# A change to a kernel

A Trainium2 kernel in Tile for eight cores. Each change is traced through the code before it is run; then its result is given, and at the end why.

## The inputs

From the reference program:

~~~python
kernel_name = 'mk_adj_preln_d4_adj_r2_d3ea9e'
~~~

The reference program's inputs, by name, type and shape, before any split over the cores:

~~~text
x: bfloat16 [8, 1024, 256]
adj: bfloat16 [8, 1024, 1024]
L0_gnn_Wq_w: bfloat16 [256, 256]
L0_gnn_Wq_b: bfloat16 [256]
L0_gnn_Wk_w: bfloat16 [256, 256]
L0_gnn_Wk_b: bfloat16 [256]
L0_gnn_Wv_w: bfloat16 [256, 256]
L0_gnn_Wv_b: bfloat16 [256]
L1_gnn_w: bfloat16 [256, 256]
L2_gnn_W: bfloat16 [256, 512]
L3_gnn_Wv: bfloat16 [256, 256]
L3_gnn_bv: bfloat16 [256]
L3_gnn_aw: bfloat16 [512, 1]
L3_gnn_ab: bfloat16 [1]
L3_gnn_Wk: bfloat16 [3, 256, 256]
L3_gnn_bk: bfloat16 [3, 256]
~~~

## The kernel

This version passes the check below.

~~~python
from concourse import mybir
from concourse.masks import make_identity
from concourse.libnrt import (
    PhysicalAddress,
    get_dma_mask_from_physical,
    logical_to_physical_core_id,
)
BF = mybir.dt.bfloat16
F32 = mybir.dt.float32
ALU = mybir.AluOpType
ACT = mybir.ActivationFunctionType
P = 128
NC = 8
D = 256
LN_EPS = 1e-5
SHARD = ("core_a", "core_b", "hbm")
def input_shard_spec():
    return {"x": (SHARD, None, None), "adj": (SHARD, None, None)}
def kernel(tc, ins, outs):
    nc = tc.nc
    out = outs[0]
    x, adj = ins["x"], ins["adj"]
    with (
        tc.sbuf_pool(name="sb", bufs=1) as sb,
        tc.sbuf_pool(name="wk", bufs=3) as wk,
        tc.psum_pool(name="ps", bufs=1) as ps,
        nc.allow_low_precision("bf16 matmul operands"),
        nc.allow_non_contiguous_dma("bias columns"),
    ):
        def mmtile(name):
            return ps.tile([P, 512], F32, name=name, tag="mm", bufs=4)
        def mmtile_bf(name):
            return ps.tile([P, 1024], BF, name=name, tag="mm", bufs=4)
        def acctile(name, w=512):
            return ps.tile([P, w], F32, name=name, tag="acc", bufs=4)
        V, S, G, T, SY = nc.vector, nc.scalar, nc.gpsimd, nc.tensor, nc.sync
        S.preload_act_table_set("natural_log_exp_and_others")
        order = tc.manual_schedule()
        order.__enter__()
        xin = [sb.tile([P, 2, D], BF, name=f"xin{g}") for g in range(4)]
        xr = x[0].rearrange("(c p) d -> p c d", p=P)
        wq = sb.tile([P, 2, D], BF, name="wq")
        wkk = sb.tile([P, 2, D], BF, name="wkk")
        bkc = sb.tile([P, 2], BF, name="bkc")
        bqc = sb.tile([P, 2], BF, name="bqc")
        adjn = [sb.tile([P, 1024], BF, name=f"adjn{c}") for c in range(NC)]
        wv = sb.tile([P, 2, D], BF, name="wv")
        bvb = sb.tile([P, D], BF, name="bvb")
        for g in range(2):
            SY.dma_start(out=xin[g][:], in_=xr[:, 2 * g:2 * g + 2, :])
        S.dma_start(out=wq[:], in_=ins["L0_gnn_Wq_w"][:].rearrange("(o p) d -> p o d", p=P))
        S.dma_start(out=wkk[:], in_=ins["L0_gnn_Wk_w"][:].rearrange("(o p) d -> p o d", p=P))
        for g in range(2, 4):
            SY.dma_start(out=xin[g][:], in_=xr[:, 2 * g:2 * g + 2, :])
        SY.dma_start(out=bqc[:], in_=ins["L0_gnn_Wq_b"][:].rearrange("(o p) -> p o", p=P))
        SY.dma_start(out=bkc[:], in_=ins["L0_gnn_Wk_b"][:].rearrange("(o p) -> p o", p=P))
        for c in range(4):
            SY.dma_start(out=adjn[c][:], in_=adj[0, c * P:(c + 1) * P, :])
        SY.dma_start(out=wv[:], in_=ins["L0_gnn_Wv_w"][:].rearrange("(o p) d -> p o d", p=P))
        SY.dma_start(out=bvb[:], in_=ins["L0_gnn_Wv_b"][:].unsqueeze(0).to_broadcast([P, D]))
        for c in range(4, NC):
            SY.dma_start(out=adjn[c][:], in_=adj[0, c * P:(c + 1) * P, :])
        ident = sb.tile([P, P], BF, name="ident")
        make_identity(nc, ident[:])
        w1 = sb.tile([P, 2, D], BF, name="w1")
        SY.dma_start(out=w1[:], in_=ins["L1_gnn_w"][:].rearrange("(f p) o -> p f o", p=P))
        w2 = sb.tile([P, 2, 512], BF, name="w2")
        SY.dma_start(out=w2[:], in_=ins["L2_gnn_W"][:].rearrange("(o p) f -> p o f", p=P))
        wk3 = sb.tile([P, 3, 2, D], BF, name="wk3")
        SY.dma_start(out=wk3[:].rearrange("p k f o -> p (k f) o"), in_=ins["L3_gnn_Wk"][:].rearrange("k (f p) o -> p (k f) o", p=P))
        u = sb.tile([P, 2, 2], F32, name="u")
        ub = sb.tile([P, 2], F32, name="ub")
        ubs = sb.tile([P, 4], F32, name="ubs")
        usf = sb.tile([P, 2, 3], F32, name="usf")
        ush = sb.tile([P, 2, 3], BF, name="ush")
        usl = sb.tile([P, 2, 3], BF, name="usl")
        ubh = sb.tile([P, 3], BF, name="ubh")
        ubl = sb.tile([P, 3], BF, name="ubl")
        u2b = sb.tile([P, 2, P], BF, name="u2b")
        bks = sb.tile([P, D], F32, name="bks")
        wv3 = sb.tile([P, 2, D], BF, name="wv3")
        awb = sb.tile([P, 512], BF, name="awb")
        bv3b = sb.tile([P, D], BF, name="bv3b")
        abb = sb.tile([P, 1], BF, name="abb")
        bk3 = sb.tile([P, 3, D], BF, name="bk3")
        G.dma_start(out=wv3[:], in_=ins["L3_gnn_Wv"][:].rearrange("(f p) o -> p f o", p=P))
        G.dma_start(out=awb[:], in_=ins["L3_gnn_aw"][:, :].rearrange("a b -> b a").to_broadcast([P, 512]))
        G.dma_start(out=bv3b[:], in_=ins["L3_gnn_bv"][:].unsqueeze(0).to_broadcast([P, D]))
        G.dma_start(out=abb[:], in_=ins["L3_gnn_ab"][:].unsqueeze(0).to_broadcast([P, 1]))
        for k in range(3):
            G.dma_start(out=bk3[:, k], in_=ins["L3_gnn_bk"][k:k + 1].to_broadcast([P, D]))
        epsc = sb.tile([P, 1], F32, name="epsc")
        V.memset(epsc[:], LN_EPS)
        ones = sb.tile([P, P], BF, name="ones")
        V.memset(ones[:], 1.0)
        vaug = sb.tile([P, NC, 257], BF, name="vaug")
        V.memset(vaug[:, :, 256:257], 1.0)
        g2 = sb.tile([P, NC, 257], BF, name="g2")
        V.memset(g2[:, :, 256:257], 1.0)
        wtile = sb.tile([P, 512], BF, name="wtile")
        V.memset(wtile[:], 1.0)
        def stats(xa, c0, tag):
            st = wk.tile([P, 2, 6], F32, name=f"st{tag}", tag="st")
            mv = wk.tile([P, 2, 2], F32, name=f"mv{tag}", tag="mv")
            for k in range(2):
                V.bn_stats(out=st[:, k, :], in_=xa[:, c0 + k, :])
            for k in range(2):
                V.bn_aggr(out=mv[:, k, :], in_=st[:, k, :])
            return mv
        def rsqrt(mv, tag):
            rstd = wk.tile([P, 2], F32, name=f"rstd{tag}", tag="rstd")
            lnv = wk.tile([P, 2], F32, name=f"lnv{tag}", tag="lnv")
            S.activation(out=lnv[:], in_=mv[:, :, 1], func=ACT.Ln, bias=epsc[:], scale=1.0)
            S.activation(out=rstd[:], in_=lnv[:], func=ACT.Exp, scale=-0.5)
            return rstd
        def norm(xa, c0, h, tag, dve=False):
            mv = stats(xa, c0, tag)
            yield
            nm = wk.tile([P, 2], F32, name=f"nm{tag}", tag="nm")
            G.tensor_scalar(out=nm[:], in0=mv[:, :, 0], scalar1=-1.0, scalar2=None, op0=ALU.mult)
            rstd = rsqrt(mv, tag)
            nmr = wk.tile([P, 2], F32, name=f"nmr{tag}", tag="nmr")
            G.tensor_tensor(out=nmr[:], in0=nm[:], in1=rstd[:], op=ALU.mult)
            yield
            if dve:
                V.tensor_scalar(out=h[:, c0 + 1, :], in0=xa[:, c0 + 1, :], scalar1=mv[:, 1, 0:1], scalar2=rstd[:, 1:2], op0=ALU.subtract, op1=ALU.mult)
            for k in range(1 if dve else 2):
                S.activation(out=h[:, c0 + k, :], in_=xa[:, c0 + k, :], func=ACT.Relu, bias=nmr[:, k:k + 1], scale=rstd[:, k:k + 1])
            yield
        h0 = sb.tile([P, NC, D], BF, name="h0", tag="h", bufs=2)
        h0T = [sb.tile([P, 2, 512], BF, name=f"h0T{g}", tag=f"hT{g}", bufs=2) for g in range(2)]
        def norm0(c0):
            g, b = c0 // 2, 0
            mv = stats(xin[g], b, f"a{c0}")
            rstd = rsqrt(mv, f"a{c0}")
            return lambda: [V.tensor_scalar(out=h0[:, c0 + k, :], in0=xin[g][:, b + k, :], scalar1=mv[:, k, 0:1], scalar2=rstd[:, k:k + 1], op0=ALU.subtract, op1=ALU.mult) for k in range(2)]
        def tr(h, c0, n, name):
            pt = mmtile_bf(name)
            for d in range(2):
                for k in range(n):
                    T.transpose(out=pt[:, (d * n + k) * P:(d * n + k + 1) * P], in_=h[:, c0 + k, d * P:(d + 1) * P], identity=ident[:])
            return pt[:, 0:2 * n * P].rearrange("p (d n) -> p d n", d=2)
        mt = sb.tile([P, 2, D], BF, name="mt")
        qk = sb.tile([P, 2], BF, name="qk")
        wvt = sb.tile([P, 2, D], BF, name="wvt")
        kb = sb.tile([P, 2], F32, name="kb")
        kpT = sb.tile([P, 2, 1024], BF, name="kpT")
        tk = sb.tile([P, NC], F32, name="tk")
        x0b = sb.tile([P, NC, D], F32, name="x0b", tag="xa")
        x1 = sb.tile([P, NC, D], F32, name="x1", tag="xb")
        h1 = sb.tile([P, NC, D], BF, name="h1", tag="h", bufs=2)
        adjT = [[sb.tile([P, 2, 512], BF, name=f"adjT{half}_{q}") for q in range(4)] for half in range(2)]
        def aT(mc, half):
            return adjT[half][mc // 2][:, mc % 2, :]
        def tr_adj(half, q, eng, acc=False):
            pa = ps.tile([P, 1024], BF, name=f"pa{half}{q}", tag="acc", bufs=4) if acc else mmtile_bf(f"pa{half}{q}")
            for m in range(2):
                mc = 2 * q + m
                for k in range(4):
                    T.transpose(out=pa[:, m * 512 + k * P:m * 512 + (k + 1) * P], in_=adjn[half * 4 + k][:, mc * P:(mc + 1) * P], identity=ident[:])
            src = pa[:].rearrange("p (m n) -> p m n", m=2)
            if eng == "v":
                V.tensor_copy(out=adjT[half][q][:], in_=src)
            else:
                S.copy(out=adjT[half][q][:], in_=src)
        def kprime(half, eng, between=None):
            pkp = {}
            for i in range(2):
                pkp[i] = mmtile(f"pkp{half}{i}")
                for d in range(2):
                    T.matmul(pkp[i][:], lhsT=mt[:, d, i * P:(i + 1) * P], rhs=h0T[half][:, d, :], start=(d == 0), stop=(d == 1))
            if between:
                between()
            for i in range(2):
                dst = kpT[:, i, half * 512:(half + 1) * 512]
                if eng[i] == "v":
                    V.tensor_scalar(out=dst, in0=pkp[i][:], scalar1=kb[:, i:i + 1], scalar2=None, op0=ALU.add)
                else:
                    S.activation(out=dst, in_=pkp[i][:], func=ACT.Identity, bias=kb[:, i:i + 1], scale=1.0)
        def keybias(half):
            pq = mmtile(f"pq{half}")
            for c in range(4):
                for d in range(2):
                    cc = half * 4 + c
                    T.matmul(pq[:, c:c + 1], lhsT=h0T[half][:, d, c * P:(c + 1) * P], rhs=qk[:, d:d + 1], start=(d == 0), stop=(d == 1))
            V.tensor_copy(out=tk[:, half * 4:half * 4 + 4], in_=pq[:, 0:4])
        def values(pr, eng):
            pv = mmtile(f"pv{pr}")
            for k in range(2):
                c = 2 * pr + k
                for d in range(2):
                    T.matmul(pv[:, k * 256:(k + 1) * 256], lhsT=h0T[c // 4][:, d, (c % 4) * P:(c % 4 + 1) * P], rhs=wvt[:, d, :], start=(d == 0), stop=(d == 1))
            src = pv[:].rearrange("p (c d) -> p c d", c=2)
            if eng == "v":
                V.tensor_copy(out=vaug[:, 2 * pr:2 * pr + 2, 0:256], in_=src)
            else:
                S.copy(out=vaug[:, 2 * pr:2 * pr + 2, 0:256], in_=src)
        deg = sb.tile([P, NC], F32, name="deg")
        part1 = sb.tile([P, 512], F32, name="part1")
        part2 = sb.tile([P, NC, D], F32, name="part2")
        def deg_g(c):
            G.tensor_tensor(out=part1[:], in0=adjn[c][:, 0:512], in1=adjn[c][:, 512:1024], op=ALU.add)
            G.tensor_tensor(out=part2[:, c, :], in0=part1[:, 0:256], in1=part1[:, 256:512], op=ALU.add)
        rdeg = sb.tile([P, NC], F32, name="rdeg")
        rdb = sb.tile([P, 1024], F32, name="rdb")
        dg = [sb.tile([P, P], BF, name=f"dg{c}") for c in range(NC)]
        prd = {}
        def degs(half):
            sl = slice(4 * half, 4 * half + 4)
            V.tensor_reduce(out=deg[:, sl], in_=part2[:, sl, :], op=ALU.add, axis=mybir.AxisListType.X)
            V.tensor_scalar(out=rdeg[:, sl], in0=deg[:, sl], scalar1=1e-6, scalar2=None, op0=ALU.max)
            V.reciprocal(out=rdeg[:, sl], in_=rdeg[:, sl])
        def diag(c, eng):
            if eng == "g":
                G.tensor_scalar(out=dg[c][:], in0=ident[:], scalar1=rdeg[:, c:c + 1], scalar2=None, op0=ALU.mult)
            else:
                S.activation(out=dg[c][:], in_=ident[:], func=ACT.Copy, scale=rdeg[:, c:c + 1])
        def degb_mm(half):
            prd[half] = mmtile(f"prd{half}")
            for k in range(4):
                T.matmul(prd[half][:, k * P:(k + 1) * P], lhsT=ones[:], rhs=dg[4 * half + k][:], start=True, stop=True)
        def degb_ev(half):
            V.tensor_copy(out=rdb[:, half * 512:(half + 1) * 512], in_=prd[half][:])
        wT = {}
        po = {}
        def score(half, k):
            pst = mmtile(f"ps{half}{k}")
            for d in range(2):
                T.matmul(pst[:], lhsT=kpT[:, d, k * P:(k + 1) * P], rhs=h0T[half][:, d, :], start=(d == 0), stop=(d == 1))
            ex = wk.tile([P, 512], BF, name=f"ex{half}{k}", tag="ex")
            S.activation(out=ex[:], in_=pst[:], func=ACT.Exp, bias=tk[:, k:k + 1], scale=1.0)
            w = wk.tile([P, 512], BF, name=f"w{half}{k}", tag="w", bufs=6)
            V.tensor_tensor(out=w[:], in0=ex[:], in1=aT(k, half), op=ALU.mult)
            wT[half, k] = w
        def pv_mm(half, i, k):
            if (half, i) not in po:
                po[half, i] = acctile(f"po{half}{i}", 257)
            T.matmul(po[half, i][:], lhsT=wT[half, k][:, i * P:(i + 1) * P], rhs=vaug[:, k, :], start=(k == 0), stop=(k == NC - 1))
        def pv(half, k):
            for i in range(4):
                pv_mm(half, i, k)
        rs0 = {}
        def epi0a(half, i):
            c = half * 4 + i
            rs0[c] = wk.tile([P, 1], F32, name=f"rs{c}", tag="rs", bufs=4)
            V.reciprocal(out=rs0[c][:], in_=po[half, i][:, 256:257])
        def epi0b(half, i):
            c = half * 4 + i
            V.scalar_tensor_tensor(out=x1[:, c, :], in0=po[half, i][:, 0:256], scalar=rs0[c][:], in1=x0b[:, c, :], op0=ALU.mult, op1=ALU.add)
        upr = [sb.tile([P, D], BF, name=f"upr{i}") for i in range(6)]
        def uprod(i):
            src, a = ((wv3[:, 0, :], wv3[:, 1, :], bv3b[:])[i // 2], i % 2)
            dst = ub[:, a:a + 1] if i >= 4 else u[:, i // 2, a:a + 1]
            V.scalar_tensor_tensor(out=upr[i][:], in0=src, scalar=1.0, in1=awb[:, a * 256:(a + 1) * 256], op0=ALU.mult, op1=ALU.mult, accum_out=dst)
        def ufin():
            V.tensor_tensor(out=ub[:, 1:2], in0=ub[:, 1:2], in1=abb[:], op=ALU.add)
            V.tensor_copy(out=ubs[:, 0:1], in_=ub[:, 0:1])
            V.tensor_scalar(out=ubs[:, 1:2], in0=ub[:, 0:1], scalar1=0.2, scalar2=None, op0=ALU.mult)
            V.tensor_copy(out=usf[:, :, 0], in_=u[:, :, 0])
            V.tensor_scalar(out=usf[:, :, 1], in0=u[:, :, 0], scalar1=0.2, scalar2=None, op0=ALU.mult)
            V.tensor_scalar(out=usf[:, :, 2], in0=u[:, :, 1], scalar1=-0.2, scalar2=None, op0=ALU.mult)
            V.tensor_scalar(out=ubs[:, 2:3], in0=ub[:, 1:2], scalar1=-0.2, scalar2=-27.631021, op0=ALU.mult, op1=ALU.add)
            V.tensor_scalar(out=ubs[:, 3:4], in0=ub[:, 1:2], scalar1=0.8, scalar2=None, op0=ALU.mult)
            V.tensor_copy(out=ush[:], in_=usf[:])
            V.tensor_copy(out=ubh[:], in_=ubs[:, 0:3])
            V.tensor_tensor(out=usl[:], in0=usf[:], in1=ush[:], op=ALU.subtract)
            V.tensor_tensor(out=ubl[:], in0=ubs[:, 0:3], in1=ubh[:], op=ALU.subtract)
            for f in range(2):
                V.tensor_scalar(out=u2b[:, f, :], in0=ones[:], scalar1=u[:, f, 1:2], scalar2=None, op0=ALU.mult)
        def h0_tr(half):
            pts = [ps.tile([P, 1024], BF, name=f"pt{half}{d}", tag="acc" if half == 0 else "mm", bufs=4) for d in range(2)]
            for d in range(2):
                for k in range(4):
                    T.transpose(out=pts[d][:, k * P:(k + 1) * P], in_=h0[:, 4 * half + k, d * P:(d + 1) * P], identity=ident[:])
            V.tensor_scalar(out=h0T[half][:, 0, :], in0=pts[0][:, 0:512], scalar1=0.0, scalar2=None, op0=ALU.max)
            S.activation(out=h0T[half][:, 1, :], in_=pts[1][:, 0:512], func=ACT.Relu)
        n0, n2 = norm0(0), norm0(2)
        warm = mmtile("warm")
        for i in range(9):
            T.matmul(warm[:], lhsT=ones[:], rhs=wtile[:], start=True, stop=True)
        for i in range(2):
            pm = mmtile(f"pm{i}")
            for o in range(2):
                T.matmul(pm[:, 0:256], lhsT=wkk[:, o, i * P:(i + 1) * P], rhs=wq[:, o, :], start=(o == 0), stop=(o == 1))
            S.copy(out=mt[:, i, :], in_=pm[:, 0:256])
        pk = mmtile("pk")
        def biascols():
            for i in range(2):
                for o in range(2):
                    T.matmul(pk[:, i:i + 1], lhsT=wq[:, o, i * P:(i + 1) * P], rhs=bkc[:, o:o + 1], start=(o == 0), stop=(o == 1))
                for o in range(2):
                    T.matmul(pk[:, 2 + i:3 + i], lhsT=wkk[:, o, i * P:(i + 1) * P], rhs=bqc[:, o:o + 1], start=(o == 0), stop=(o == 1))
            S.copy(out=kb[:], in_=pk[:, 0:2])
            S.copy(out=qk[:], in_=pk[:, 2:4])
        n0()
        n2()
        h0_tr(0)
        n4 = norm0(4)
        n6 = norm0(6)
        biascols()
        kprime(0, "sv")
        n4()
        n6()
        tr_adj(0, 0, "v", acc=True)
        keybias(0)
        score(0, 0)
        tr_adj(0, 1, "v", acc=True)
        score(0, 1)
        pvw = mmtile_bf("pvw")
        for o in range(2):
            for d in range(2):
                T.transpose(out=pvw[:, d * 256 + o * P:d * 256 + (o + 1) * P], in_=wv[:, o, d * P:(d + 1) * P], identity=ident[:])
        S.copy(out=wvt[:], in_=pvw[:, 0:512].rearrange("p (d o) -> p d o", d=2))
        h0_tr(1)
        score(0, 2)
        for c in range(NC):
            G.tensor_tensor(out=x0b[:, c, :], in0=xin[c // 2][:, c % 2, :], in1=bvb[:], op=ALU.add)
        G.tensor_tensor(out=bks[:], in0=bk3[:, 0, :], in1=bk3[:, 1, :], op=ALU.add)
        G.tensor_tensor(out=bks[:], in0=bks[:], in1=bk3[:, 2, :], op=ALU.add)
        values(0, "v")
        tr_adj(0, 2, "s", acc=True)
        kprime(1, "vs")
        values(1, "v")
        score(0, 3)
        for c in range(NC):
            deg_g(c)
        pv(0, 0)
        keybias(1)
        tr_adj(0, 3, "v")
        pv(0, 1)
        score(0, 4)
        values(2, "v")
        pv(0, 2)
        score(0, 5)
        uprod(0)
        uprod(1)
        pv(0, 3)
        values(3, "s")
        score(0, 6)
        uprod(2)
        uprod(3)
        pv(0, 4)
        score(0, 7)
        uprod(4)
        uprod(5)
        tr_adj(1, 0, "s")
        score(1, 0)
        def last(half):
            for i in range(4):
                for k in range(5, NC):
                    pv_mm(half, i, k)
                epi0a(half, i)
                if i:
                    epi0b(half, i - 1)
                if half and i == 2:
                    next(nb4)
            epi0b(half, 3)
        last(0)
        tr_adj(1, 1, "s")
        score(1, 1)
        score(1, 2)
        tr_adj(1, 2, "v")
        pv(1, 0)
        nb0 = norm(x1, 0, h1, "b0")
        nb2 = norm(x1, 2, h1, "b2")
        nb4 = norm(x1, 4, h1, "b4")
        nb6 = norm(x1, 6, h1, "b6")
        next(nb0)
        pv(1, 1)
        score(1, 3)
        next(nb0)
        pv(1, 2)
        tr_adj(1, 3, "v")
        score(1, 4)
        next(nb2)
        pv(1, 3)
        score(1, 5)
        next(nb0)
        pv(1, 4)
        score(1, 6)
        score(1, 7)
        next(nb2)
        next(nb2)
        w2t = sb.tile([P, 4, D], BF, name="w2t")
        pw2 = mmtile_bf("pw2")
        for f in range(4):
            for o in range(2):
                T.transpose(out=pw2[:, f * 256 + o * P:f * 256 + (o + 1) * P], in_=w2[:, o, f * P:(f + 1) * P], identity=ident[:])
        last(1)
        next(nb4)
        next(nb6)
        next(nb4)
        next(nb6)
        next(nb6)
        S.copy(out=w2t[:], in_=pw2[:].rearrange("p (f o) -> p f o", f=4))
        def agg(acc, h, half, mcs):
            for mc in mcs:
                for f in range(2):
                    T.matmul(acc[half][f][:], lhsT=h[:, mc, f * P:(f + 1) * P], rhs=aT(mc, half), start=(mc == 0), stop=(mc == NC - 1))
        x2 = sb.tile([P, NC, D], F32, name="x2", tag="xa")
        h2 = sb.tile([P, NC, D], BF, name="h2", tag="h", bufs=2)
        acc = [[acctile(f"ag1{half}{f}") for f in range(2)] for half in range(2)]
        ags = {}
        def ev1(half, eng="ss"):
            ag = wk.tile([P, 2, 512], BF, name=f"ag1s{half}", tag="ag", bufs=2)
            for f in range(2):
                (S.copy if eng[f] == "s" else V.tensor_copy)(out=ag[:, f, :], in_=acc[half][f][:])
            ags[half] = ag
        nn = {}
        def out1(half, pr):
            ag = ags[half]
            pw = mmtile(f"pw1{half}{pr}")
            for k in range(2):
                for f in range(2):
                    T.matmul(pw[:, k * 256:(k + 1) * 256], lhsT=ag[:, f, (2 * pr + k) * P:(2 * pr + k + 1) * P], rhs=w1[:, f, :], start=(f == 0), stop=(f == 1))
            c0 = half * 4 + pr * 2
            V.tensor_tensor(out=x2[:, c0:c0 + 2, :], in0=pw[:].rearrange("p (c d) -> p c d", c=2), in1=x1[:, c0:c0 + 2, :], op=ALU.add)
            nn[c0] = norm(x2, c0, h2, f"c{c0}")
            next(nn[c0])
        agg(acc, h1, 0, range(0, 4))
        agg(acc, h1, 1, range(0, 4))
        degs(0)
        degs(1)
        for c in range(4):
            diag(c, "g")
        agg(acc, h1, 0, range(4, 8))
        ev1(0, "sv")
        for c in range(4, 8):
            diag(c, "s")
        agg(acc, h1, 1, range(4, 6))
        out1(0, 0)
        out1(0, 1)
        agg(acc, h1, 1, range(6, 8))
        ev1(1, "ss")
        next(nn[0])
        next(nn[0])
        degb_mm(0)
        degb_mm(1)
        out1(1, 0)
        next(nn[2])
        next(nn[2])
        out1(1, 1)
        x3 = sb.tile([P, NC, D], F32, name="x3", tag="xb")
        h3 = sb.tile([P, NC, D], BF, name="h3", tag="h", bufs=2)
        h2T = [sb.tile([P, 2, 512], BF, name=f"h2T{g}", tag=f"hT{g}", bufs=2) for g in range(2)]
        acc = [[acctile(f"ag2{half}{f}") for f in range(2)] for half in range(2)]
        pw = {}
        def ev2(half):
            ag = wk.tile([P, 2, 512], BF, name=f"ag2s{half}", tag="ag", bufs=2)
            for f in range(2):
                V.tensor_tensor(out=ag[:, f, :], in0=acc[half][f][:], in1=rdb[:, half * 512:(half + 1) * 512], op=ALU.mult)
            ags[half] = ag
        def self2(p):
            pw[p] = mmtile(f"pw2{p}")
            for k in range(2):
                cc = 2 * p + k
                for f in range(2):
                    T.matmul(pw[p][:, k * 256:(k + 1) * 256], lhsT=h2T[cc // 4][:, f, (cc % 4) * P:(cc % 4 + 1) * P], rhs=w2t[:, f, :], start=(k == 0 and f == 0), stop=False, skip_group_check=True)
        def out2(p):
            for k in range(2):
                i = 2 * (p % 2) + k
                for f in range(2):
                    T.matmul(pw[p][:, k * 256:(k + 1) * 256], lhsT=ags[p // 2][:, f, i * P:(i + 1) * P], rhs=w2t[:, 2 + f, :], start=False, stop=(f == 1), skip_group_check=True)
            c0 = 2 * p
            V.scalar_tensor_tensor(out=x3[:, c0:c0 + 2, :], in0=pw[p][:].rearrange("p (c d) -> p c d", c=2), scalar=0.0, in1=x2[:, c0:c0 + 2, :], op0=ALU.max, op1=ALU.add)
            nn[c0] = norm(x3, c0, h3, f"d{c0}", dve=p > 0)
            next(nn[c0])
        def h2_tr(half):
            src = tr(h2, 4 * half, 4, f"ph2{half}")
            (S.copy if half else V.tensor_copy)(out=h2T[half][:], in_=src)
        next(nn[4])
        agg(acc, h2, 0, range(0, 2))
        agg(acc, h2, 1, range(0, 2))
        h2_tr(0)
        next(nn[4])
        next(nn[6])
        agg(acc, h2, 0, range(2, 4))
        agg(acc, h2, 1, range(2, 4))
        next(nn[6])
        degb_ev(0)
        degb_ev(1)
        ufin()
        agg(acc, h2, 0, range(4, 8))
        ev2(0)
        h3T = [sb.tile([P, 2, 256], BF, name=f"h3T{p}") for p in range(4)]
        gB = sb.tile([P, 1024], BF, name="gB")
        ec = [sb.tile([P, 4, 3], F32, name=f"ec{g}") for g in range(2)]
        z1 = sb.tile([P, NC, D], F32, name="z1", tag="xa")
        rsx = sb.tile([P, NC], F32, name="rsx")
        y = sb.tile([P, NC, D], BF, name="y")
        alT = [[sb.tile([P, 512], BF, name=f"al{half}_{j}") for j in range(NC)] for half in range(2)]
        def h3_tr(p, eng="s"):
            src = tr(h3, 2 * p, 2, f"ph3{p}")
            if eng == "s":
                S.activation(out=h3T[p][:], in_=src, func=ACT.Relu)
            else:
                V.tensor_scalar(out=h3T[p][:], in0=src, scalar1=0.0, scalar2=None, op0=ALU.max)
        def rowfac(half):
            pg = mmtile(f"pg{half}")
            for k in range(2):
                for f in range(2):
                    T.matmul(pg[:, k * 256:(k + 1) * 256], lhsT=u2b[:, f, :], rhs=h3T[2 * half + k][:, f, :], start=(f == 0), stop=(f == 1))
            S.activation(out=gB[:, half * 512:(half + 1) * 512], in_=pg[:], func=ACT.Exp, bias=ubs[:, 3:4], scale=0.8)
        def colfac(half):
            psc = ps.tile([P, 4, 3], F32, name=f"psc{half}", tag="mm", bufs=4)
            for c in range(4):
                cc = half * 4 + c
                for f in range(2):
                    for k, w in enumerate((ush, usl)):
                        T.matmul(psc[:, c, :], lhsT=h3T[cc // 2][:, f, (cc % 2) * P:(cc % 2 + 1) * P], rhs=w[:, f, :], start=(f == 0 and k == 0), stop=False)
                for k, w in enumerate((ubh, ubl)):
                    T.matmul(psc[:, c, :], lhsT=ones[0:1, :], rhs=w[0:1, :], start=False, stop=(k == 1))
            S.activation(out=ec[half][:], in_=psc[:], func=ACT.Exp)
        def alphas(todo):
            ts = []
            for n in range(len(todo) + 1):
                if n < len(todo):
                    half, j, eng = todo[n]
                    t = wk.tile([P, 512], BF, name=f"t{half}{j}", tag="t", bufs=4)
                    e = ec[j // 4][:, j % 4, :]
                    V.tensor_scalar(out=t[:], in0=gB[:, half * 512:(half + 1) * 512], scalar1=e[:, 0:1], scalar2=e[:, 1:2], op0=ALU.mult, op1=ALU.max)
                    ts.append(t)
                    if eng == "g":
                        G.tensor_tensor(out=alT[half][j][:], in0=t[:], in1=aT(j, half), op=ALU.mult)
                if n and todo[n - 1][2] == "v":
                    half, j, eng = todo[n - 1]
                    V.tensor_tensor(out=alT[half][j][:], in0=ts[n - 1][:], in1=aT(j, half), op=ALU.mult)
        pzs = {}
        def zprod(c):
            pz = acctile(f"pz{c}") if c < 4 else mmtile(f"pz{c}")
            for k in range(2):
                for f in range(2):
                    T.matmul(pz[:, k * 256:(k + 1) * 256], lhsT=h3T[c // 2][:, f, (c % 2) * P:(c % 2 + 1) * P], rhs=wk3[:, 2 - k, f, :], start=(f == 0), stop=(f == 1))
            pzs[c] = pz
        def zev(c):
            S.copy(out=g2[:, c, 0:256], in_=pzs[c][:, 0:256])
            S.copy(out=z1[:, c, :], in_=pzs[c][:, 256:512])
        pt1 = {}
        def hop1(c, js):
            if c not in pt1:
                pt1[c] = acctile(f"pt1{c}", 257)
            for j in js:
                T.matmul(pt1[c][:], lhsT=alT[c // 4][j][:, (c % 4) * P:(c % 4 + 1) * P], rhs=g2[:, j, :], start=(j == 1), stop=(j == 6))
        def yrow_a(cs):
            for c in cs:
                V.tensor_tensor(out=rsx[:, c:c + 1], in0=pt1[c][:, 256:257], in1=ec[c // 4][:, c % 4, 2:3], op=ALU.add)
            for c in cs:
                V.reciprocal(out=rsx[:, c:c + 1], in_=rsx[:, c:c + 1])
        def yrow_b(c):
            V.scalar_tensor_tensor(out=y[:, c, :], in0=pt1[c][:, 0:256], scalar=rsx[:, c:c + 1], in1=z1[:, c, :], op0=ALU.mult, op1=ALU.add)
        self2(0)
        h2_tr(1)
        out2(0)
        self2(1)
        out2(1)
        next(nn[0])
        next(nn[0])
        agg(acc, h2, 1, range(4, 8))
        ev2(1)
        next(nn[2])
        next(nn[2])
        self2(2)
        self2(3)
        h3_tr(0)
        out2(2)
        h3_tr(1)
        out2(3)
        zprod(0)
        rowfac(0)
        next(nn[4])
        next(nn[4])
        colfac(0)
        next(nn[6])
        zev(0)
        next(nn[6])
        zprod(1)
        h3_tr(2)
        zprod(2)
        alphas([(0, 0, "g"), (0, 1, "v"), (0, 2, "g"), (0, 3, "v")])
        h3_tr(3)
        zprod(3)
        zev(1)
        colfac(1)
        rowfac(1)
        zprod(4)
        zev(2)
        zev(3)
        zprod(5)
        zev(4)
        zprod(6)
        zev(5)
        zprod(7)
        zev(6)
        zev(7)
        alphas([(0, 4, "g"), (0, 5, "v"), (0, 6, "g"), (0, 7, "v"), (1, 0, "g")] + [(1, j, "g" if j in (2, 4) else "v") for j in range(1, 8)])
        for j in (1, 0, 3, 2, 5, 7, 4, 6):
            for c in range(4):
                hop1(c, [j])
        yrow_a(range(4))
        for c in range(4):
            yrow_b(c)
        for c in range(4, 8):
            hop1(c, (1, 0, 3, 2, 5, 7, 4, 6))
            yrow_a([c])
            yrow_b(c)
        outc = [sb.tile([P, D], BF, name=f"outc{c}") for c in range(NC)]
        land = [sb.tile([P, 8, D], BF, name=f"land{c}") for c in range(NC)]
        z0 = {}
        def zlast(c):
            pz = mmtile(f"pzz{c}")
            for f in range(2):
                T.matmul(pz[:, 0:256], lhsT=h3T[c // 2][:, f, (c % 2) * P:(c % 2 + 1) * P], rhs=wk3[:, 0, f, :], start=(f == 0), stop=(f == 1))
            z0[c] = wk.tile([P, D], F32, name=f"z0{c}", tag="z0")
            V.tensor_tensor(out=z0[c][:], in0=pz[:, 0:256], in1=bks[:], op=ALU.add)
        zlast(0)
        zlast(1)
        for c in range(NC):
            pt2 = acctile(f"pt2{c}", 256)
            for j in range(NC):
                T.matmul(pt2[:], lhsT=alT[c // 4][j][:, (c % 4) * P:(c % 4 + 1) * P], rhs=y[:, j, :], start=(j == 0), stop=(j == NC - 1))
            if c + 2 < NC:
                zlast(c + 2)
            hh = wk.tile([P, D], F32, name=f"hh{c}", tag="hh")
            V.scalar_tensor_tensor(out=hh[:], in0=pt2[:], scalar=rsx[:, c:c + 1], in1=z0[c][:], op0=ALU.mult, op1=ALU.add)
            V.scalar_tensor_tensor(out=outc[c][:], in0=hh[:], scalar=0.0, in1=x3[:, c, :], op0=ALU.max, op1=ALU.add)
        for c in range(NC):
            SY.dma_start(out=out[0, c * P:(c + 1) * P, :], in_=outc[c][:])
        order.__exit__(None, None, None)
        with tc.collective(replica_groups=[list(range(8))], shared_outs=[l[:] for l in land], sems=NC) as cc:
            for arm in tc.SwitchCoreId([mybir.EngineType.Pool]):
                r = arm.logical % 8
                def phys(rank, arm=arm, r=r):
                    return logical_to_physical_core_id(arm.logical - r + rank, arm.node_id_4, trn_type="TRN2")
                root = phys(0)
                if r == 0:
                    cc.wait_entry_barrier(synchronizes=[l[:] for l in land])
                    inc = sum(bin(get_dma_mask_from_physical(phys(s), root)).count("1") for s in range(1, 8))
                    for c in range(NC):
                        cc.wait_inc(cc.sems[c], inc, acquire=[land[c][:]])
                        nc.gpsimd.dma_start(out=out[1:8, c * P:(c + 1) * P, :].rearrange("r p d -> p r d"), in_=land[c][:, 1:8, :])
                else:
                    pa = PhysicalAddress.from_phys(root, node_id=arm.node_id_4)
                    mask = get_dma_mask_from_physical(arm.pa.phys, root)
                    for c in range(NC):
                        cc.remote_dma(land[c][:, r, :], outc[c][:], remote_sem=cc.sems[c], pid=pa.pnc, routing_id=pa.rid, dma_engine_mask=mask)
~~~

## The check

Each version is built for the chip and then run in the instruction-level simulator with its race detector on. The run must end, and the outputs must be finite and agree with the reference within bounds. A version can fail by a data race, a semaphore race, a deadlock, NaN or inf, wrong values, a read of memory that it has not written, or a refusal by the build. The simulator fills memory that was never written with NaN and refuses most reads of bytes that still belong to an earlier tile. Tile gives a tile its slot at its first write; tiles of one tag take their slots in the order in which the code first writes them, while other ready work may be reordered; a deadlock over slots is found when the kernel is built. The race detector takes semaphore waits and drains, with what follows from them, as order. Queue order serves between TensorE's matmuls and transposes, except in the row-tile case below; on another engine it does not order a compute instruction's write after an earlier compute instruction's read, whatever the distance. It also counts as data races, when nothing orders them, two engines on one PSUM bank and 32-partition quadrant, reads included; two matmuls from different row tiles of one tiling mode into one bank and quadrant; and two Pool instructions in which different Q7 cores both read or both write the same 16 partitions, the cores being counted from each operand's start partition. A wait on an engine's compute instruction covers its earlier compute instructions. Most reads of SBUF or PSUM bytes last written under another tensor's name are refused, padding included.

## Change 1, to the kernel above

~~~diff
--- before.py
+++ after.py
@@ -43,23 +43,25 @@
         wkk = sb.tile([P, 2, D], BF, name="wkk")
         bkc = sb.tile([P, 2], BF, name="bkc")
         bqc = sb.tile([P, 2], BF, name="bqc")
-        adjn = [sb.tile([P, 1024], BF, name=f"adjn{c}") for c in range(NC)]
+        adjn = [[sb.tile([P, 4, D], BF, name=f"adjn{half}{q}") for q in range(4)] for half in range(2)]
         wv = sb.tile([P, 2, D], BF, name="wv")
         bvb = sb.tile([P, D], BF, name="bvb")
-        for g in range(2):
-            SY.dma_start(out=xin[g][:], in_=xr[:, 2 * g:2 * g + 2, :])
+        def load_adj(half, q):
+            SY.dma_start(out=adjn[half][q][:], in_=adj[0, half * 512:(half + 1) * 512, q * D:(q + 1) * D].rearrange("(k p) m -> p k m", p=P))
         S.dma_start(out=wq[:], in_=ins["L0_gnn_Wq_w"][:].rearrange("(o p) d -> p o d", p=P))
         S.dma_start(out=wkk[:], in_=ins["L0_gnn_Wk_w"][:].rearrange("(o p) d -> p o d", p=P))
-        for g in range(2, 4):
+        S.dma_start(out=bqc[:], in_=ins["L0_gnn_Wq_b"][:].rearrange("(o p) -> p o", p=P))
+        S.dma_start(out=bkc[:], in_=ins["L0_gnn_Wk_b"][:].rearrange("(o p) -> p o", p=P))
+        for g in range(4):
             SY.dma_start(out=xin[g][:], in_=xr[:, 2 * g:2 * g + 2, :])
-        SY.dma_start(out=bqc[:], in_=ins["L0_gnn_Wq_b"][:].rearrange("(o p) -> p o", p=P))
-        SY.dma_start(out=bkc[:], in_=ins["L0_gnn_Wk_b"][:].rearrange("(o p) -> p o", p=P))
-        for c in range(4):
-            SY.dma_start(out=adjn[c][:], in_=adj[0, c * P:(c + 1) * P, :])
+        load_adj(0, 0)
+        load_adj(0, 1)
         SY.dma_start(out=wv[:], in_=ins["L0_gnn_Wv_w"][:].rearrange("(o p) d -> p o d", p=P))
+        load_adj(0, 2)
+        load_adj(0, 3)
         SY.dma_start(out=bvb[:], in_=ins["L0_gnn_Wv_b"][:].unsqueeze(0).to_broadcast([P, D]))
-        for c in range(4, NC):
-            SY.dma_start(out=adjn[c][:], in_=adj[0, c * P:(c + 1) * P, :])
+        for q in range(4):
+            load_adj(1, q)
         ident = sb.tile([P, P], BF, name="ident")
         make_identity(nc, ident[:])
         w1 = sb.tile([P, 2, D], BF, name="w1")
@@ -70,12 +72,8 @@
         SY.dma_start(out=wk3[:].rearrange("p k f o -> p (k f) o"), in_=ins["L3_gnn_Wk"][:].rearrange("k (f p) o -> p (k f) o", p=P))
         u = sb.tile([P, 2, 2], F32, name="u")
         ub = sb.tile([P, 2], F32, name="ub")
-        ubs = sb.tile([P, 4], F32, name="ubs")
-        usf = sb.tile([P, 2, 3], F32, name="usf")
+        ubs = sb.tile([P, 2], F32, name="ubs")
         ush = sb.tile([P, 2, 3], BF, name="ush")
-        usl = sb.tile([P, 2, 3], BF, name="usl")
-        ubh = sb.tile([P, 3], BF, name="ubh")
-        ubl = sb.tile([P, 3], BF, name="ubl")
         u2b = sb.tile([P, 2, P], BF, name="u2b")
         bks = sb.tile([P, D], F32, name="bks")
         wv3 = sb.tile([P, 2, D], BF, name="wv3")
@@ -155,9 +153,8 @@
         def tr_adj(half, q, eng, acc=False):
             pa = ps.tile([P, 1024], BF, name=f"pa{half}{q}", tag="acc", bufs=4) if acc else mmtile_bf(f"pa{half}{q}")
             for m in range(2):
-                mc = 2 * q + m
                 for k in range(4):
-                    T.transpose(out=pa[:, m * 512 + k * P:m * 512 + (k + 1) * P], in_=adjn[half * 4 + k][:, mc * P:(mc + 1) * P], identity=ident[:])
+                    T.transpose(out=pa[:, m * 512 + k * P:m * 512 + (k + 1) * P], in_=adjn[half][q][:, k, m * P:(m + 1) * P], identity=ident[:])
             src = pa[:].rearrange("p (m n) -> p m n", m=2)
             if eng == "v":
                 V.tensor_copy(out=adjT[half][q][:], in_=src)
@@ -196,18 +193,19 @@
             else:
                 S.copy(out=vaug[:, 2 * pr:2 * pr + 2, 0:256], in_=src)
         deg = sb.tile([P, NC], F32, name="deg")
-        part1 = sb.tile([P, 512], F32, name="part1")
-        part2 = sb.tile([P, NC, D], F32, name="part2")
-        def deg_g(c):
-            G.tensor_tensor(out=part1[:], in0=adjn[c][:, 0:512], in1=adjn[c][:, 512:1024], op=ALU.add)
-            G.tensor_tensor(out=part2[:, c, :], in0=part1[:, 0:256], in1=part1[:, 256:512], op=ALU.add)
+        part = [sb.tile([P, 4, D], F32, name=f"dsum{g}") for g in range(2)]
+        def deg_g(half):
+            a = adjn[half]
+            G.tensor_tensor(out=part[half][:], in0=a[0][:], in1=a[1][:], op=ALU.add)
+            for q in (2, 3):
+                G.tensor_tensor(out=part[half][:], in0=part[half][:], in1=a[q][:], op=ALU.add)
         rdeg = sb.tile([P, NC], F32, name="rdeg")
         rdb = sb.tile([P, 1024], F32, name="rdb")
         dg = [sb.tile([P, P], BF, name=f"dg{c}") for c in range(NC)]
         prd = {}
         def degs(half):
             sl = slice(4 * half, 4 * half + 4)
-            V.tensor_reduce(out=deg[:, sl], in_=part2[:, sl, :], op=ALU.add, axis=mybir.AxisListType.X)
+            V.tensor_reduce(out=deg[:, sl], in_=part[half][:], op=ALU.add, axis=mybir.AxisListType.X)
             V.tensor_scalar(out=rdeg[:, sl], in0=deg[:, sl], scalar1=1e-6, scalar2=None, op0=ALU.max)
             V.reciprocal(out=rdeg[:, sl], in_=rdeg[:, sl])
         def diag(c, eng):
@@ -254,17 +252,12 @@
             V.scalar_tensor_tensor(out=upr[i][:], in0=src, scalar=1.0, in1=awb[:, a * 256:(a + 1) * 256], op0=ALU.mult, op1=ALU.mult, accum_out=dst)
         def ufin():
             V.tensor_tensor(out=ub[:, 1:2], in0=ub[:, 1:2], in1=abb[:], op=ALU.add)
-            V.tensor_copy(out=ubs[:, 0:1], in_=ub[:, 0:1])
-            V.tensor_scalar(out=ubs[:, 1:2], in0=ub[:, 0:1], scalar1=0.2, scalar2=None, op0=ALU.mult)
-            V.tensor_copy(out=usf[:, :, 0], in_=u[:, :, 0])
-            V.tensor_scalar(out=usf[:, :, 1], in0=u[:, :, 0], scalar1=0.2, scalar2=None, op0=ALU.mult)
-            V.tensor_scalar(out=usf[:, :, 2], in0=u[:, :, 1], scalar1=-0.2, scalar2=None, op0=ALU.mult)
-            V.tensor_scalar(out=ubs[:, 2:3], in0=ub[:, 1:2], scalar1=-0.2, scalar2=-27.631021, op0=ALU.mult, op1=ALU.add)
-            V.tensor_scalar(out=ubs[:, 3:4], in0=ub[:, 1:2], scalar1=0.8, scalar2=None, op0=ALU.mult)
-            V.tensor_copy(out=ush[:], in_=usf[:])
-            V.tensor_copy(out=ubh[:], in_=ubs[:, 0:3])
-            V.tensor_tensor(out=usl[:], in0=usf[:], in1=ush[:], op=ALU.subtract)
-            V.tensor_tensor(out=ubl[:], in0=ubs[:, 0:3], in1=ubh[:], op=ALU.subtract)
+            V.tensor_copy(out=ush[:, :, 0], in_=u[:, :, 0])
+            V.tensor_tensor(out=ub[:, 1:2], in0=ub[:, 1:2], in1=ub[:, 0:1], op=ALU.add)
+            V.tensor_scalar(out=ush[:, :, 1], in0=u[:, :, 0], scalar1=0.2, scalar2=None, op0=ALU.mult)
+            V.tensor_scalar(out=ush[:, :, 2], in0=u[:, :, 1], scalar1=-0.2, scalar2=None, op0=ALU.mult)
+            V.tensor_scalar(out=ubs[:, 0:1], in0=ub[:, 1:2], scalar1=0.8, scalar2=None, op0=ALU.mult)
+            V.tensor_scalar(out=ubs[:, 1:2], in0=ub[:, 1:2], scalar1=-0.2, scalar2=-27.631021, op0=ALU.mult, op1=ALU.add)
             for f in range(2):
                 V.tensor_scalar(out=u2b[:, f, :], in0=ones[:], scalar1=u[:, f, 1:2], scalar2=None, op0=ALU.mult)
         def h0_tr(half):
@@ -296,15 +289,15 @@
         n2()
         h0_tr(0)
         n4 = norm0(4)
-        n6 = norm0(6)
+        tr_adj(0, 0, "v", acc=True)
         biascols()
         kprime(0, "sv")
+        n6 = norm0(6)
         n4()
+        keybias(0)
+        tr_adj(0, 1, "v", acc=True)
+        score(0, 0)
         n6()
-        tr_adj(0, 0, "v", acc=True)
-        keybias(0)
-        score(0, 0)
-        tr_adj(0, 1, "v", acc=True)
         score(0, 1)
         pvw = mmtile_bf("pvw")
         for o in range(2):
@@ -322,8 +315,8 @@
         kprime(1, "vs")
         values(1, "v")
         score(0, 3)
-        for c in range(NC):
-            deg_g(c)
+        deg_g(0)
+        deg_g(1)
         pv(0, 0)
         keybias(1)
         tr_adj(0, 3, "v")
@@ -484,7 +477,8 @@
         ev2(0)
         h3T = [sb.tile([P, 2, 256], BF, name=f"h3T{p}") for p in range(4)]
         gB = sb.tile([P, 1024], BF, name="gB")
-        ec = [sb.tile([P, 4, 3], F32, name=f"ec{g}") for g in range(2)]
+        ec = [sb.tile([P, 4, 2], F32, name=f"ec{g}") for g in range(2)]
+        epi = [sb.tile([P, 4], F32, name=f"epi{g}") for g in range(2)]
         z1 = sb.tile([P, NC, D], F32, name="z1", tag="xa")
         rsx = sb.tile([P, NC], F32, name="rsx")
         y = sb.tile([P, NC, D], BF, name="y")
@@ -500,17 +494,15 @@
             for k in range(2):
                 for f in range(2):
                     T.matmul(pg[:, k * 256:(k + 1) * 256], lhsT=u2b[:, f, :], rhs=h3T[2 * half + k][:, f, :], start=(f == 0), stop=(f == 1))
-            S.activation(out=gB[:, half * 512:(half + 1) * 512], in_=pg[:], func=ACT.Exp, bias=ubs[:, 3:4], scale=0.8)
+            S.activation(out=gB[:, half * 512:(half + 1) * 512], in_=pg[:], func=ACT.Exp, bias=ubs[:, 0:1], scale=0.8)
         def colfac(half):
             psc = ps.tile([P, 4, 3], F32, name=f"psc{half}", tag="mm", bufs=4)
             for c in range(4):
                 cc = half * 4 + c
                 for f in range(2):
-                    for k, w in enumerate((ush, usl)):
-                        T.matmul(psc[:, c, :], lhsT=h3T[cc // 2][:, f, (cc % 2) * P:(cc % 2 + 1) * P], rhs=w[:, f, :], start=(f == 0 and k == 0), stop=False)
-                for k, w in enumerate((ubh, ubl)):
-                    T.matmul(psc[:, c, :], lhsT=ones[0:1, :], rhs=w[0:1, :], start=False, stop=(k == 1))
-            S.activation(out=ec[half][:], in_=psc[:], func=ACT.Exp)
+                    T.matmul(psc[:, c, :], lhsT=h3T[cc // 2][:, f, (cc % 2) * P:(cc % 2 + 1) * P], rhs=ush[:, f, :], start=(f == 0), stop=(f == 1))
+            S.activation(out=ec[half][:], in_=psc[:, :, 0:2], func=ACT.Exp)
+            S.activation(out=epi[half][:], in_=psc[:, :, 2], func=ACT.Exp, bias=ubs[:, 1:2])
         def alphas(todo):
             ts = []
             for n in range(len(todo) + 1):
@@ -538,12 +530,12 @@
         pt1 = {}
         def hop1(c, js):
             if c not in pt1:
-                pt1[c] = acctile(f"pt1{c}", 257)
+                pt1[c] = mmtile(f"pt1{c}")[:, 0:257] if c in (4, 5) else acctile(f"pt1{c}", 257)
             for j in js:
-                T.matmul(pt1[c][:], lhsT=alT[c // 4][j][:, (c % 4) * P:(c % 4 + 1) * P], rhs=g2[:, j, :], start=(j == 1), stop=(j == 6))
+                T.matmul(pt1[c][:, 0:257], lhsT=alT[c // 4][j][:, (c % 4) * P:(c % 4 + 1) * P], rhs=g2[:, j, :], start=(j == 1), stop=(j == 6))
         def yrow_a(cs):
             for c in cs:
-                V.tensor_tensor(out=rsx[:, c:c + 1], in0=pt1[c][:, 256:257], in1=ec[c // 4][:, c % 4, 2:3], op=ALU.add)
+                V.tensor_tensor(out=rsx[:, c:c + 1], in0=pt1[c][:, 256:257], in1=epi[c // 4][:, c % 4:c % 4 + 1], op=ALU.add)
             for c in cs:
                 V.reciprocal(out=rsx[:, c:c + 1], in_=rsx[:, c:c + 1])
         def yrow_b(c):
@@ -613,13 +605,12 @@
             z0[c] = wk.tile([P, D], F32, name=f"z0{c}", tag="z0")
             V.tensor_tensor(out=z0[c][:], in0=pz[:, 0:256], in1=bks[:], op=ALU.add)
         zlast(0)
-        zlast(1)
         for c in range(NC):
             pt2 = acctile(f"pt2{c}", 256)
             for j in range(NC):
                 T.matmul(pt2[:], lhsT=alT[c // 4][j][:, (c % 4) * P:(c % 4 + 1) * P], rhs=y[:, j, :], start=(j == 0), stop=(j == NC - 1))
-            if c + 2 < NC:
-                zlast(c + 2)
+            if c + 1 < NC:
+                zlast(c + 1)
             hh = wk.tile([P, D], F32, name=f"hh{c}", tag="hh")
             V.scalar_tensor_tensor(out=hh[:], in0=pt2[:], scalar=rsx[:, c:c + 1], in1=z0[c][:], op0=ALU.mult, op1=ALU.add)
             V.scalar_tensor_tensor(out=outc[c][:], in0=hh[:], scalar=0.0, in1=x3[:, c, :], op0=ALU.max, op1=ALU.add)
~~~

### Trace

1. Hunks in diff order:
- Loads: `adjn` becomes `adjn[half][q]`, eight `[P, 4, D]` bf16 tiles (2048 B per partition, as before), filled by `load_adj`. `bqc` and `bkc` move to the `S` queue.
- `ubs` shrinks to `[P, 2]`; `usf`, `usl`, `ubh`, `ubl` go.
- `tr_adj`: the transposes read `adjn[half][q][:, k, m*P:(m+1)*P]`.
- `deg_g`, `degs`: `part[half]`, `[P, 4, D]` fp32, replaces `part1` and `part2`.
- `ufin`: new bias algebra, with `ush` written directly.
- Opening: `tr_adj(0, 0)`, `norm0(6)`, `keybias(0)`, `tr_adj(0, 1)` and `n6()` are reordered.
- `ec` becomes `[P, 4, 2]`; `epi` is new; `rowfac`, `colfac` and `yrow_a` index them.
- `hop1`: rows 4 and 5 take tag `mm`.
- Tail: `zlast` runs one chunk ahead, not two.

2. Adjacency layout. `load_adj` takes rows half*512 to half*512+511 and columns q*256 to q*256+255, as `"(k p) m -> p k m"`. Thus `adjn[half][q][p, k, m]` is adj[half*512+k*128+p, q*256+m]. The old transpose read tile half*4+k, columns (2q+m)*128 onward; the new one reads m*128 inside block q, which is q*256+m*128. For half 1, q 3, m 1, k 3: rows 896 to 1023, columns 896 to 1023, both ways. All eight tiles are loaded: (0,0), (0,1), (0,2), (0,3), then (1,0) to (1,3). The SBUF side keeps partitions in dim 0, as the Trainium skill's SBUF page requires.

3. Degrees. `part[half][p, k, d]` is the sum over q of adj[row, q*256+d]; the X reduce over d gives four row sums, written to `deg[:, sl]` with c = 4*half+k. That matches the old row order. The second and third adds read `part[half]` as fp32 with a bf16 `in1`, element on element in place; `bks` plus `bk3` already has that dtype pair on Pool. Could two Q7 cores meet on the same partitions? Every operand starts at partition 0, so core k touches only 16k to 16k+15. The three chained Pool instructions depend through a tracked tile, so Tile supplies the waits. Space falls by the 2 KiB of `part1`.

4. Opening order, data. `score(0, 0)` needs `kpT` half 0, `tk[:, 0:4]`, `aT(0, 0)` and `h0T[0]`. Their writers are `kprime(0)`, `keybias(0)`, `tr_adj(0, 0)` and `h0_tr(0)`, all above it. `biascols` still precedes `kprime(0)` (for `kb`) and `keybias(0)` (for `qk`). `score(0, 2)` reads `adjT[0][1]`, filled by `tr_adj(0, 1)` earlier. `n6()` writes `h0` chunks 6 and 7 before `h0_tr(1)` reads them.

5. Opening order, engine cycles. Vector runs: `n4` stats, the adjT copy, the `kprime` add, `n6` stats, `n4()`, the `tk` copy, the second adjT copy, the score multiply, `n6()`. Scalar runs: `n4`'s Ln and Exp, two `biascols` copies, the `kprime` activation, `n6`'s Ln and Exp, the score Exp. `n6`'s Ln waits on stats whose Vector predecessors need only the adjacency load, PE results and no later Scalar work. The score multiply waits for an Exp needing `tk`, which Vector wrote earlier. No loop forms.

6. Slots early. Tag `acc` order: pt00, pt01, pa00, pa01, pa02, then po00 to po03. pa02 takes pt00's slot, released by `h0_tr(0)`'s Vector max; po00 takes pt01's, po01 to po03 those of pa00 to pa02, all evacuated earlier. Tag `mm` opens warm, pm0, pm1, pk, pkp00, pkp01, as before. In `wk`, `mv` has three slots: a6 takes a0's, whose last reader `n0()` lies well above.

7. Bias algebra. Before, e = h·u0 + ub0 and r = h·u1 + ub1, with the weight max(exp(e + 0.8r), exp(0.2e)), which is exp(leaky(e+r))·exp(-0.2r). Now e = h·u0 and r = h·u1 + ub0 + ub1. The sum e+r is unchanged; the per-row factor exp(-0.2r) changes, but numerator, row sum and `epi` = exp(-0.2r - 27.631) all carry it, so it cancels in `rsx`. In `ufin`, `ub[:, 1:2]` gains `abb`, then `ub[:, 0:1]`, before `ubs` takes 0.8 and -0.2 times it. `rowfac` uses `ubs[:, 0:1]` and `epi` uses `ubs[:, 1:2]`: consistent.

8. Precision. Does dropping `usl` break the bounds? `ush` now rounds u to bf16, a relative error of at most 2^-9 per coefficient. The row factor always used the bf16 `u2b` for its half of the logit, so the column half gains an error of the same kind. The printed lines do not give the bounds; the added error looks of the size already tolerated.

9. `colfac`. Per c, two matmuls with `start` on f 0 and `stop` on f 1 write 3 columns. Groups run one after another in one bank; the next `first_mm` clears bits, not data, by the PSUM page of the Trainium skill, and no group is reopened. All 12 columns are written. The first Exp reads `psc[:, :, 0:2]` as [P,4,2] into `ec`; the second reads `psc[:, :, 2]` as [P,4] into `epi` with a `[P, 1]` bias. Both are legal ScalarE reads of fp32 PSUM. `alphas` uses only e columns 0 and 1; `yrow_a` takes `epi[c // 4][:, c % 4:c % 4 + 1]`, so no reader of the old third column remains.

10. `hop1` slots. After pz4 to pz7, tag `mm` gives pt14 the slot of pz4 and pt15 that of pz5, freed by `zev(4)` and `zev(5)`, already issued. pzz0 and pzz1 take those of pz6 and pz7; pzz2 takes pt14's, released by `yrow_b(4)`, far above. Tag `acc`: pt10 to pt13 follow pz0 to pz3; pt16 and pt17 take pt10's and pt11's after `yrow_b(0)` and `yrow_b(1)`; pt20 takes pt12's. The view `[:, 0:257]` is 1028 B in a 2 KiB bank, and column 256 lies inside it.

11. Tail. `zlast(c + 1)` runs before `hh(c)`; c = 6 makes z0[7], and c = 7 makes none. z0[c] always exists before its read, and two of three slots are live.

12. Weighing. No ordering, slot, shape or coverage fault was found. The riskiest new access is `epi` from `psc[:, :, 2]` with the folded bias; step 7's cancellation closes its value, and the `ush` matmuls with `stop=(f == 1)` close its writes. The remaining doubt is bf16 rounding of u. The forecast is that this version passes.

Verdict before the run: it passes the check (chance of passing: 88 in 100).

### Result

The version passed the check.

## Why change 1 passed

A near version deadlocked:

~~~text
concourse.bass_interp.DeadlockException: Deadlock detected!
Tile part1_203 (needed by I-437, InstTensorTensor from kernel.py::200) is waiting for a slot of tag 'part1' (without tag= or offset=, a tile's tag is its name) of pool 'sb' (bufs=1); all of that tag's slots are held by part1_204.
If the tiles on a line above must be live at the same time, raise bufs= for their tag or give some of them another tag.
Core 0, ins I-438, InstTensorTensor from kernel.py::201 deadlocked waiting for instruction I-437, InstTensorTensor from kernel.py::200 to start in instruction I-438
[cut]
~~~

From that version to this one:

~~~diff
--- before.py
+++ after.py
@@ -194,11 +194,10 @@
                 S.copy(out=vaug[:, 2 * pr:2 * pr + 2, 0:256], in_=src)
         deg = sb.tile([P, NC], F32, name="deg")
-        part = [sb.tile([P, 4, D], F32, name=f"part{g}") for g in range(2)]
-        part1 = sb.tile([P, 4, D], F32, name="part1")
+        part = [sb.tile([P, 4, D], F32, name=f"dsum{g}") for g in range(2)]
         def deg_g(half):
             a = adjn[half]
             G.tensor_tensor(out=part[half][:], in0=a[0][:], in1=a[1][:], op=ALU.add)
-            G.tensor_tensor(out=part1[:], in0=a[2][:], in1=a[3][:], op=ALU.add)
-            G.tensor_tensor(out=part[half][:], in0=part[half][:], in1=part1[:], op=ALU.add)
+            for q in (2, 3):
+                G.tensor_tensor(out=part[half][:], in0=part[half][:], in1=a[q][:], op=ALU.add)
         rdeg = sb.tile([P, NC], F32, name="rdeg")
         rdb = sb.tile([P, 1024], F32, name="rdb")
~~~

The place where it could most easily have broken is the new degree sum in `deg_g`. In pool `sb` with `bufs=1`, a tile without `tag=` or `offset=` takes its name as tag, as the message states, so two live tiles of one name, with no `bufs=` of their own, compete for one slot.

The near version named its list `f"part{g}"`, which gives part0 and part1, and also kept a scratch tile `name="part1"`. Its message says part1_203, needed by I-437, waits for a slot held by part1_204. The message's lines 200 and 201 are, by the hunk header, the first and second `tensor_tensor` of `deg_g`, so the order is this: the scratch was written first, in `deg_g(0)`. `deg_g(1)` then writes `part[1]` (I-437), which needs that slot. I-438, the next `tensor_tensor`, writes the scratch again, so the scratch cannot be released, and I-438 in turn waits for I-437 to start.

The passing version uses `name=f"dsum{g}"`, so the two sums have tags dsum0 and dsum1, each used by one tile. It also drops the scratch: `for q in (2, 3):` adds `a[q][:]` into `part[half]` in place. The values hold, since `adjn[half][q]` carries columns q*256 onward of the same four row blocks, and `degs` reduces `part[half][:]` over X.

On a chip. No chip run of this version is shown, and a pass in the simulator leaves that open.

The trace in hindsight. Steps 2 and 3 carried the values of the degree sum, and steps 7 and 9 those of the folded bias. Step 8 has a false number: bf16 keeps 8 significant bits, so rounding to nearest errs by up to about 2^-8 per coefficient, not 2^-9. Step 1 is wrong that `rowfac` indexes `ec` or `epi`; its only change is to `ubs[:, 0:1]`. Step 5's "only" leaves out `kb`, which the `kprime` add reads and Scalar writes earlier, in `biascols`; its conclusion stands. The larger gap is one of cover: steps 6 and 10 recount PSUM slots and `mv`, but step 3 follows `part[half]` without asking which tag its tiles take in `sb`, the point on which the near version deadlocked. Step 8 rested on bounds that are not printed; the pass settles that the bf16-only `ush` stays within the check. It also settles, for the build and the simulator, the reordered opening of step 5 and the slot order of step 10.

To carry over. To carry over, as a rule: when a change adds tiles with formatted names to a pool with `bufs=1`, expand every name and look for another live tile of that name or with that name as its `tag=`, because a tile without `tag=` or `offset=` takes its name as its tag and so, unless it passes its own `bufs=`, shares the one slot.
